# Two-layer transformer decoder with self-attention, cross-attention and routed experts

A Trainium2 kernel in raw Bass, and a series of changes to it. Each change is traced through the code, then its result is given.

The kernel runs two decoder layers over 16 sequences of 56 tokens, each with self-attention, cross-attention over 1500 context positions and gated experts. In cross-attention the tensor engine fills PSUM banks 0 to 2 with three key blocks per slot, transposes exponentiated tiles through banks 3 and 4, accumulates the values product in banks 5 and 6, and uses bank 7 for row-sum reciprocals and, in layer 1, for projections. The vector engine takes maxima and scales outputs, the scalar engine takes exponentials, the two share the copies out of PSUM, and GPSIMD splits operands into high and low parts in `HL`. Views of `HL`, `QO` and the probability buffers are reused between phases and batches. Counting semaphores per layer, such as `m["scores"]`, `m["exp"]`, `m["tr"]` and `m["invc"]`, order all engines, and each group's last products and `sums`, save the last batch's, are issued during the next group's first slot.

## The inputs

The reference program's inputs, by name, type and shape:

~~~text
x: float32 [16, 56, 128]
ctx_1024: float32 [16, 1500, 128]
fside_SxS2_0: float32 [56, 1500]
L0_attn_Wq: float32 [128, 128]
L0_attn_Wk: float32 [128, 128]
L0_attn_Wv: float32 [128, 128]
L0_attn_Wo: float32 [128, 128]
L0_xattn_W_q: float32 [128, 1024]
L0_xattn_W_k: float32 [128, 1024]
L0_xattn_W_v: float32 [128, 1024]
L0_xattn_W_out: float32 [1024, 128]
L0_xattn_b_out: float32 [128]
L0_ffn_gate_w: float32 [128, 8]
L0_ffn_w1: float32 [8, 128, 512]
L0_ffn_w2: float32 [8, 512, 128]
L1_attn_wq_c: float32 [128]
L1_attn_wq_b: float32 [128]
L1_attn_wk_c: float32 [128]
L1_attn_wk_b: float32 [128]
L1_attn_wv_c: float32 [128]
L1_attn_wv_b: float32 [128]
L1_attn_wo_c: float32 [128]
L1_attn_wo_b: float32 [128]
L1_xattn_W_q: float32 [128, 128]
L1_xattn_b_q: float32 [128]
L1_xattn_W_k: float32 [128, 128]
L1_xattn_b_k: float32 [128]
L1_xattn_W_v: float32 [128, 128]
L1_xattn_b_v: float32 [128]
L1_xattn_W_o: float32 [128, 128]
L1_xattn_b_o: float32 [128]
L1_ffn_Wg: float32 [128, 8]
L1_ffn_bg: float32 [8]
L1_ffn_Wt: float32 [128, 1]
L1_ffn_bt: float32 [1]
L1_ffn_W1: float32 [8, 128, 512]
L1_ffn_b1: float32 [8, 512]
L1_ffn_W2: float32 [8, 512, 128]
L1_ffn_b2: float32 [8, 128]
~~~

## The kernel

This version passes the check below. Parts that the changes do not touch are left out, as marked.

~~~python
import math
import numpy as np
import concourse.bass as bass
from concourse import mybir
from contextlib import ExitStack
B, S, D = 16, 56, 128
NTOK = B * S
HALF = NTOK // 2
HB = B // 2
NH = 16
HQ = NH * S
NT = HQ // 128
HD = D // NH
XD = 64
S2 = 1500
KC = 125
NC = S2 // KC
KB = 500
NKB = S2 // KB
E = 8
FF = 512
NF = FF // 128
CAP = 2 * S // E
EPS = 1e-5
THRESHOLD = 0.125
TROWS = (128, 2 * S)
GROUPS = ((4, 3), (4, 4))
GA = 4
QUAD = 4 * HD
WCOLS = E + 1
HL_COLS = 4 * S2 + 4 * HQ + 2 * NC * 128 + 6 * 512 + S2 + HQ
CONST_LOADS = 6
SA_LOADS, XA_LOADS, FFN_LOADS = 12, 9, 6 + B
def decoder_kernel(nc, t, out):
    fp32, fp32r = mybir.dt.float32, mybir.dt.float32r
    ALU, ACT, AX = mybir.AluOpType, mybir.ActivationFunctionType, mybir.AxisListType.X
    ctx = ExitStack()
    with ctx:
        def sb(name, shape, dt=fp32):
            return ctx.enter_context(nc.sbuf_tensor(name, shape, dt))
        def sem(name):
            return ctx.enter_context(nc.semaphore(name))
# ... lines 43 to 60 left out
        gate_b = sb("gate_b", [S, WCOLS])
        b1 = sb("b1", [128, 2, E * NF])
        b2 = sb("b2", [128, D])
        X = sb("X", [128, NTOK])
        QO = sb("QO", [128, B, HQ])
        ctxT = sb("ctxT", [128, S2])
        ctxV = sb("ctxV", [128, NC, 128])
        prob = [sb("prob_a", [128, 4, S2]), sb("prob_b", [128, 3, S2])]
        part_max = sb("part_max", [128, 2, NKB])
        neg_max = sb("neg_max", [128, 2 * GA])
        part_sum = sb("part_sum", [128, 2 * GA, NKB])
        row_sum = sb("row_sum", [128, 2 * GA])
        row_inv = sb("row_inv", [128, 2 * GA])
        inv_diag = [sb(f"inv_diag{i}", [128, 4, 128]) for i in range(2)]
        inv_cols = sb("inv_cols", [128, 512])
        pause = sb("pause", [128, 1])
        HL = sb("HL", [128, HL_COLS], fp32r)
        hl_taken = [0]
        def halved(rows, cols):
            at = hl_taken[0]
            hl_taken[0] += cols
            assert hl_taken[0] <= HL_COLS, hl_taken
            return HL[0:rows, at:at + cols]
        kH, kL, qH, qL = ([halved(128, n) for i in range(2)] for n in (S2, S2, HQ, HQ))
        vH, vL = (halved(128, NC * 128).rearrange("p (c d) -> p c d", c=NC) for i in range(2))
        pH, pL = ([halved(128, 512) for i in range(3)] for i in range(2))
        bias_rows = halved(128, S2)
        bias_sel = halved(128, HQ)
        w1 = [ctxT[:, i * FF:(i + 1) * FF] for i in range(2)]
        w2 = [ctxV[:, i * NF:(i + 1) * NF, :] for i in range(2)]
        k_now = vo_fold[:, :, :].rearrange("p h c -> p (h c)")[:, 4 * 128:4 * 128 + S2]
        hl_taken = [0]
        kH_flat, kL_flat = halved(128, S2), halved(128, S2)
        k_quad = [[halved(3 * QUAD, S2) for j in range(4)] for i in range(2)]
        q_quad_diag = [halved(3 * QUAD, HQ) for i in range(2)]
        def tile_prob(l, g, j):
            if l == 1 and g == 1 and j == 3:
                return ctxV[:, :, :].rearrange("p c d -> p (c d)")[0:TROWS[l], 0:S2]
            return prob[g][0:TROWS[l], j, :]
        hidden = prob[0][:, :, 0:NTOK]
        QO_flat = QO[:, :, :].rearrange("p b q -> p (b q)")
        taken = [0]
        def carve(rows, cols):
            at = taken[0]
            taken[0] += cols
            assert taken[0] <= B * HQ
            return QO_flat[0:rows, at:at + cols]
        q_all = carve(128, NTOK)
        out_q = carve(128, B * 4 * S)
        q_quad = carve(3 * QUAD, 4 * NTOK).rearrange("p (j t) -> p j t", j=4)
        q_diag1 = carve(3 * QUAD, HQ)
        wq_quad = carve(128, 4 * 3 * QUAD).rearrange("p (j r c) -> p j r c", j=4, r=3)
        vals = [carve(128, NC * 128).rearrange("p (c d) -> p c d", c=NC) for i in range(2)]
        pT = [carve(128, 512) for i in range(3)]
        taken = [NTOK]
        q_diag = [carve(128, HQ) for i in range(2)]
        k_all = carve(128, NTOK)
        att = carve(128, B * 4 * S)
        wo_quad = carve(128, 4 * 128).rearrange("p (r o) -> p r o", r=4)
        v_flat = carve(S, B * D)
# ... lines 121 to 126 left out
        taken = [0]
        w_blk = carve(128, NTOK).rearrange("p (b s) -> p b s", b=B)
        w_blk_e = carve(128, 2 * NTOK).rearrange("p (a s) -> p a s", a=2)
        w_cols = carve(128, 2 * NTOK).rearrange("p (a s) -> p a s", a=2)
        gate = carve(S, B * WCOLS).rearrange("p (b e) -> p b e", b=B)
        gate2 = carve(S, B * E).rearrange("p (b e) -> p b e", b=B)
# ... lines 133 to 139 left out
        XC, SQ, XN = (prob1[:, i * NTOK:(i + 1) * NTOK] for i in range(3))
# ... lines 141 to 143 left out
        PS = ctx.enter_context(nc.psum_tensor("PS", [128, 8, 512], fp32))
        PSF = PS[:, :, :].rearrange("p a b -> p (a b)")
        def two(bank):
            return PS[:, bank:bank + 2, 0:HALF]
        def halves(x):
            return x.rearrange("p (a b) -> p a b", a=2)
# ... lines 150 to 158 left out
        pool_count = [0]
        names = ("q k v qkv diag wo scores sub exp norm tr vnow trc pv att out").split()
        sa = [{n: sem(f"sa{l}_{n}") for n in names} for l in range(2)]
        fold_mm, fold_ev = sem("fold_mm"), sem("fold_ev")
        bias_split = sem("bias_split")
        names = ("q diag scores mx exp tr trc pv idiag inv invc norm out "
                 "qh trh tra stack kspl vspl kmm kev vmm vev vo wo qp qpa qpd").split()
        xa = [{n: sem(f"xa{l}_{n}") for n in names} for l in range(2)]
# ... lines 167 to 172 left out
            def __init__(self):
                self.count = 0
            def link(self, eng, ins):
                ins.then_inc(dve_step, 1)
                self.count = self.count + 1
                eng.wait_ge(dve_step, self.count)
# ... lines 179 to 194 left out
        def norm_scalar(act, n):
            act.wait_ge(ln_centred, n + 1)
            nc.scalar.activation(SQ[:, :], XC[:, :], ACT.Square).then_inc(ln_squared, 1)
            act.wait_ge(ln_var, n + 1)
            nc.scalar.activation(halves(SQ[:, :]), two(2), ACT.Sqrt, bias=eps[:, 0:1]).then_inc(ln_std, 1)
        def norm_vector(dve, n, chain):
            dve.wait_ge(ln_mean, n + 1)
            nc.vector.tensor_tensor(halves(XC[:, :]), halves(X[:, :]), two(0), ALU.subtract)\
                .then_inc(ln_centred, 1)
            dve.wait_ge(ln_std, n + 1)
            chain.link(dve, nc.vector.reciprocal(SQ[:, :], SQ[:, :]))
            nc.vector.tensor_tensor(XN[:, :], XC[:, :], SQ[:, :], ALU.mult).then_inc(xn_ready, 1)
        def wait_past(eng, signal, b, back):
            if not isinstance(b, int) or b >= back:
                eng.wait_ge(signal, b - (back - 1))
        def live(b):
            return not isinstance(b, int) or 0 <= b < B
        def rounds(eng, step):
            for i in range(4):
                step(i, i % 2)
            with eng.Fori(4, B - 3, 2) as i:
                step(i, 0)
                step(i + 1, 1)
            for i in range(B - 2, B + 2):
                step(i, i % 2)
        def self_tensor(pe, l, n):
# ... lines 221 to 233 left out
            pe.wait_ge(m["qkv"], 3)
            def scores(b, p):
                wait_past(pe, m["sub"], b, 2)
                pe.wait_ge(m["diag"], b + 1)
                for j in range(NT):
                    mm = nc.tensor.matmul(PS[:, p, j * S:(j + 1) * S], q_diag[p][:, j * 128:(j + 1) * 128],
                                          k_all[:, bass.ds(b * S, S)], start=True, stop=True)
                mm.then_inc(m["scores"], 1)
            def turn(b, p):
                pe.wait_ge(m["norm"], b + 1)
                base = (2 + 2 * p) * 512
                for j in range(NT):
                    mm = nc.tensor.transpose(PSF[:, base + j * 128:base + (j + 1) * 128],
                                             sm_p[p][:, j * S:j * S + 128], ident[:, :])
                mm.then_inc(m["tr"], 1)
            def await_values(b):
                pe.wait_ge(m["vnow"], b + 1)
                pe.wait_ge(m["trc"], b + 1)
                wait_past(pe, m["att"], b, 2)
            def values(b, p):
                for j in range(4):
                    r = slice(32 * j, 32 * j + 32)
                    mm = nc.tensor.matmul(PS[r, 6 + p, 0:4 * S], v_now[p][:, r],
                                          sm_pT[p][:, j * 4 * S:(j + 1) * 4 * S], start=True, stop=True)
                mm.then_inc(m["pv"], 1)
            scores(0, 0)
            scores(1, 1)
            def step(i, p):
                if live(i + 2):
                    scores(i + 2, p)
                if live(i - 2):
                    await_values(i - 2)
                if live(i - 1):
                    turn(i - 1, 1 - p)
                if live(i - 2):
                    values(i - 2, p)
# ... lines 270 to 277 left out
        def self_gpsimd(pool, l):
            m = sa[l]
            def diagonal(b, p):
                wait_past(pool, m["scores"], b, 2)
                q = q_all[:, bass.ds(b * S, S)].rearrange("p (a q) -> p a q", a=1)
                nc.gpsimd.tensor_tensor(
                    q_diag[p][:, :].rearrange("p (h q) -> p h q", h=NH), q.broadcast_to([128, NH, S]),
                    head_mask[:, :].rearrange("p (h a) -> p h a", a=1).broadcast_to([128, NH, S]),
                    ALU.mult).then_inc(m["diag"], 1)
# ... lines 287 to 299 left out
        def self_scalar(act, l):
            m = sa[l]
            def exps(b, p):
                act.wait_ge(m["sub"], b + 1)
                wait_past(act, m["norm"], b, 2)
                nc.scalar.activation(sm_d[p][:, :, :], sm_d[p][:, :, :], ACT.Exp).then_inc(m["exp"], 1)
            def copy_probs(b, p):
                act.wait_ge(m["tr"], b + 1)
                wait_past(act, m["pv"], b, 2)
                base = (2 + 2 * p) * 512
                nc.scalar.activation(sm_pT[p][:, 0:HQ], PSF[0:S, base:base + HQ], ACT.Copy).then_inc(m["trc"], 1)
            def take_values(b, p):
                wait_past(act, m["pv"], b, 2)
                nc.scalar.activation(v_now[p][:, :], v_flat[:, bass.ds(b * D, D)], ACT.Copy).then_inc(m["vnow"], 1)
            def copy_out(b, p):
                act.wait_ge(m["pv"], b + 1)
                nc.scalar.activation(att[:, bass.ds(b * 4 * S, 4 * S)], PS[:, 6 + p, 0:4 * S], ACT.Copy)\
                    .then_inc(m["att"], 1)
            act.wait_ge(m["qkv"], 3)
            exps(0, 0)
            def step(i, p):
                if live(i + 1):
                    exps(i + 1, 1 - p)
                if live(i - 2):
                    copy_out(i - 2, p)
                if live(i - 1):
                    take_values(i - 1, 1 - p)
                    copy_probs(i - 1, 1 - p)
            rounds(act, step)
        def self_vector(dve, l, chain):
# ... lines 330 to 359 left out
            def stat(p, k):
                return sm_stat[:, p, k, :]
            def spread(x):
                return x.rearrange("p (j a) -> p j a", a=1).broadcast_to([128, NT, S])
            def centre(b, p):
                dve.wait_ge(m["scores"], b + 1)
                sc = PS[:, p, 0:NT * S].rearrange("p (j k) -> p j k", j=NT)
                chain.link(dve, nc.vector.tensor_reduce(stat(p, 0), sc, AX, ALU.max))
                wait_past(dve, m["norm"], b, 2)
                nc.vector.tensor_tensor(sm_d[p][:, :, :], sc, spread(stat(p, 0)), ALU.subtract)\
                    .then_inc(m["sub"], 1)
            def normalise(b, p):
                dve.wait_ge(m["exp"], b + 1)
                chain.link(dve, nc.vector.tensor_reduce(stat(p, 1), sm_d[p][:, :, :], AX, ALU.add))
                chain.link(dve, nc.vector.reciprocal(stat(p, 2), stat(p, 1)))
                wait_past(dve, m["tr"], b, 2)
                nc.vector.tensor_tensor(sm_p[p][:, 0:NT * S].rearrange("p (j s) -> p j s", j=NT), sm_d[p][:, :, :], spread(stat(p, 2)), ALU.mult)\
                    .then_inc(m["norm"], 1)
            centre(0, 0)
            start = chain.count
            def step(i, p):
                if live(i):
                    chain.count = i * 3 + start
                if live(i + 1):
                    centre(i + 1, 1 - p)
                if live(i):
                    normalise(i, p)
# ... lines 387 to 402 left out
        def fold_scalar(act):
            for k in range(8):
                act.wait_ge(fold_mm, k + 1)
                dst = (qk_fold, vo_fold)[k // 4][:, :, :].rearrange("p (g a) c -> p a g c", a=2)
                nc.scalar.activation(dst[:, k // 2 % 2, 4 * (k % 2):4 * (k % 2) + 4, :],
                                     PS[:, k, :].rearrange("p (h c) -> p h c", h=4), ACT.Copy,
                                     scale=XD ** -0.5 if k < 4 else 1.0).then_inc(fold_ev, 1)
        def bias_vector(dve, chain):
            f, s = prob0[:, 0:S2], prob0[:, S2:S2 + HQ]
            dve.wait_ge(ld_bias, 48)
            nc.vector.tensor_copy(bias_sel, s)
            chain.link(dve, nc.vector.tensor_copy(bias_rows, f))
            nc.vector.tensor_tensor(bias_rows[64:128, :], f[64:128, :], bias_rows[64:128, :].bitcast(fp32),
                                    ALU.subtract).then_inc(bias_split, 1)
        def by_scalar(g, k):
            return k % 3 == 0 or g == 0 and k % 3 == 2
        def slot_chunks(l, s):
            if s < GA:
                return 1, range(3 * s, 3 * s + 3)
            n = NC // GROUPS[l][1]
            return 0, range(n * (s - GA), n * (s - GA) + n)
        def copied(m, b, g, k):
            mine = [(h, c) for h in range(2) for c in range(NC) if by_scalar(h, c) == by_scalar(g, k)]
            return m["tra" if by_scalar(g, k) else "trc"], len(mine) * b + mine.index((g, k)) + 1
        def cross_tensor(pe, l, n):
            m = xa[l]
            tiles = sum(GROUPS[l])
            pe.wait_ge(xn_ready, n + 1)
            if l == 0:
                pe.wait_ge(fold_ev, 8)
                for h in range(NH):
# ... lines 434 to 436 left out
                    for a in range(2):
                        mm = nc.tensor.matmul(PS[:, 2 * p + a, 0:HALF], qk_fold[:, h, :],
                                              XN[:, a * HALF:(a + 1) * HALF], start=True, stop=True)
                    mm.then_inc(m["qp"], 1)
                pe.wait_ge(m["qpa"], NH // 2)
                pe.wait_ge(m["qpd"], NH // 2)
                pe.wait_ge(bias_split, 1)
            else:
                pe.wait_ge(ld_xa, 16 * XA_LOADS)
                pe.wait_ge(m["vo"], 1)
                for j in range(4):
                    for a in range(2):
                        mm = nc.tensor.matmul(PS[0:3 * QUAD, 2 * j + a, 0:HALF],
                                              wq_quad[:, j, :, :].rearrange("p r c -> p (r c)"),
                                              XN[:, a * HALF:(a + 1) * HALF], start=True, stop=True)
                    mm.then_inc(m["qp"], 1)
                pe.wait_ge(m["qpd"], 4)
            def project(b, par, piece):
                if piece == 0:
                    pe.wait_ge(ld_k[1], (b + 1) * 16)
                    wait_past(pe, m["invc"], 2 * b, 4)
                    if not isinstance(b, int) or b:
                        pe.wait_ge(m["vev"], 3 * b)
                if piece == 3:
                    wait_past(pe, m["invc"], 2 * b, 3)
                if piece < 3:
                    if piece:
                        pe.wait_ge(m["kev"], 3 * b + piece)
                    nc.tensor.matmul(PS[:, 7, 0:KB], xa_w[:, 1, :], ctxT[:, piece * KB:(piece + 1) * KB],
                                     start=True, stop=True).then_inc(m["kmm"], 1)
                else:
                    if piece == 3:
                        pe.wait_ge(m["kev"], 3 * b + 3)
                    else:
                        pe.wait_ge(m["vev"], 3 * b + piece - 3)
                    for j in range(4):
                        c = 4 * (piece - 3) + j
                        mm = nc.tensor.matmul(PS[0:KC, 7, j * 128:(j + 1) * 128],
                                              ctxT[:, c * KC:(c + 1) * KC], xa_w[:, 2, :],
                                              start=True, stop=True)
                    mm.then_inc(m["vmm"], 1)
            def scores(b, par, s, j):
                if s == 0 and j == 0:
                    pe.wait_ge(m["q"], 2 * b + 2 if l == 0 else b + 1)
                    if l == 0:
                        pe.wait_ge(m["kspl"], b + 1)
                    else:
                        pe.wait_ge(m["stack"], 12 * 16 * b + 12 * 16)
                rows = slice(s * TROWS[l], (s + 1) * TROWS[l])
                cols = slice(j * KB, (j + 1) * KB)
                dst = PS[0:TROWS[l], j, 0:KB]
                wait_past(pe, m["exp"], NKB * (tiles * b + s) + j, NKB)
                if l == 0:
                    nc.tensor.matmul(dst, qH[par][:, rows], kH[par][:, cols], start=True, stop=False)
                    nc.tensor.matmul(dst, qH[par][:, rows], kL[par][:, cols], start=False, stop=False)
                    nc.tensor.matmul(dst, qL[par][:, rows], kH[par][:, cols], start=False, stop=False)
                    mm = nc.tensor.matmul(dst, bias_sel[:, rows], bias_rows[:, cols], start=False, stop=True)
                else:
                    mm = nc.tensor.matmul(dst, q_quad_diag[par][:, rows], k_quad[par][s % 4][:, cols],
                                          start=True, stop=True)
                mm.then_inc(m["scores"], 1)
            def transposes(b, g, k):
                at = 2 * NC * b + NC * g + k
                size, n = GROUPS[l][g], TROWS[l]
                if k == 0:
                    pe.wait_ge(m["exp"], NKB * (tiles * b + (GA if g == 0 else tiles)))
                if l == 0:
                    wait_past(pe, m["trc"], at, 2)
                elif k >= 2:
                    pe.wait_ge(*copied(m, b, g, k - 2))
                elif g == 1:
                    pe.wait_ge(*copied(m, b, 0, k - 2 + NC))
                elif not isinstance(b, int) or b:
                    pe.wait_ge(*copied(m, b - 1, 1, k - 2 + NC))
                for j in range(size):
                    mm = nc.tensor.transpose(PS[0:KC, 3 + k % 2, j * n:(j + 1) * n],
                                             tile_prob(l, g, j)[:, k * KC:(k + 1) * KC], ident[0:n, 0:n])
                mm.then_inc(m["tr"], 1)
            def product(b, par, g, k):
                at = 2 * NC * b + NC * g + k
                size = GROUPS[l][g]
                if k == 0:
                    wait_past(pe, m["norm"], 2 * b + g, 2)
                if l == 0:
                    if g == 0 and k % 4 == 0:
                        pe.wait_ge(m["vspl"], 3 * b + k // 4 + 1)
                    pe.wait_ge(m["trc"], at + 1)
                    dst, n, p = PS[:, 5 + g, 0:128 * size], 128 * size, k % 3
                    v_hi, v_lo = vH[0:KC, k, :], vL[0:KC, k, :]
                    p_hi, p_lo = pH[p][0:KC, 0:n], pL[p][0:KC, 0:n]
                    nc.tensor.matmul(dst, v_hi, p_hi, start=k == 0, stop=False)
                    nc.tensor.matmul(dst, v_lo, p_hi, start=False, stop=False)
                    mm = nc.tensor.matmul(dst, v_hi, p_lo, start=False, stop=k == NC - 1)
                else:
                    if g == 0 and k == 0:
                        pe.wait_ge(m["vev"], 3 * b + 3)
                    pe.wait_ge(*copied(m, b, g, k))
                    n = TROWS[l]
                    for j in range(4):
                        r = slice(32 * j, 32 * j + 32)
                        mm = nc.tensor.matmul(PS[r, 5 + g, 0:n], vals[par][0:KC, k, r],
                                              pT[k % 3][0:KC, j * n:(j + 1) * n], start=k == 0, stop=k == NC - 1)
                mm.then_inc(m["pv"], 1)
            def sums(b, g):
                size = GROUPS[l][g]
                pe.wait_ge(m["idiag"], 2 * b + g + 1)
                wait_past(pe, m["invc"], 2 * b + g, 1)
                if l == 1 and not (isinstance(b, int) and b + (2 if g else 1) >= B):
                    pe.wait_ge(m["kev" if g else "vev"], 3 * b + (9 if g else 6))
                if l == 0:
                    mm = nc.tensor.matmul(PS[:, 7, 0:128 * size], ones[:, :],
                                          inv_diag[g][:, 0:size, :].rearrange("p a b -> p (a b)"),
                                          start=True, stop=True)
                else:
                    n, cols = TROWS[l], inv_diag[g][:, :, :].rearrange("p a b -> p (a b)")
                    for j in range(4):
                        mm = nc.tensor.matmul(PS[32 * j:32 * j + 32, 7, 0:n], ones[0:n, 0:32],
                                              cols[0:n, j * n:(j + 1) * n], start=True, stop=True)
                mm.then_inc(m["inv"], 1)
            def products(b, par, g, k, first):
                if k >= 2:
                    product(b, par, g, k - 2)
                elif not first:
                    pb, pp, pg = (b, par, 0) if g else (b - 1, 1 - par, 1)
                    product(pb, pp, pg, NC - 2 + k)
                    if k == 1:
                        sums(pb, pg)
            def batch(b, par):
                first = isinstance(b, int) and b == 0
                last = isinstance(b, int) and b == B - 1
                for s in range(tiles):
                    g, ks = slot_chunks(l, s)
                    at = (b, par, 0) if g == 0 else (b - 1, 1 - par, 1)
                    if g == 1 and first:
                        ks = ()
                    mixed = l == 1 and ks and ks[0] > 0
                    scores(b, par, s, 0)
                    if not mixed:
                        scores(b, par, s, 1)
                        scores(b, par, s, 2)
                    for i, k in enumerate(ks):
                        transposes(at[0], g, k)
                        if mixed and i < 2:
                            scores(b, par, s, i + 1)
                        products(*at, k, first and g == 0)
                    if l == 1 and not last and s not in (3, 7):
                        project(b + 1, 1 - par, s if s < 3 else s - 1)
            if l == 1:
                for piece in range(6):
                    project(0, 0, piece)
            batch(0, 0)
            batch(1, 1)
            batch(2, 0)
            with pe.Fori(3, B - 2, 2) as i:
                batch(i, 1)
                batch(i + 1, 0)
            batch(B - 1, 1)
            for k in range(NC):
                transposes(B - 1, 1, k)
                products(B - 1, 1, 1, k, False)
            product(B - 1, 1, 1, NC - 2)
            product(B - 1, 1, 1, NC - 1)
            sums(B - 1, 1)
            pe.wait_ge(m["norm"], 2 * B)
            if l == 1:
                pe.wait_ge(m["wo"], 1)
            parts = NH if l == 0 else 4
            for h in range(parts):
                for a in range(2):
                    if l == 0:
                        x = QO[:, a * HB:(a + 1) * HB, h * S:(h + 1) * S]
                    else:
                        x = out_q.rearrange("p (b q) -> p b q", b=B)[:, a * HB:(a + 1) * HB, h * S:(h + 1) * S]
                    mm = nc.tensor.matmul(PS[:, a, 0:HALF], vo_fold[:, h, :], x,
                                          start=h == 0, stop=h == parts - 1)
            mm.then_inc(m["out"], 1)
        def cross_gpsimd(pool, l):
            m = xa[l]
            tiles = sum(GROUPS[l])
            if l == 1:
                pool.wait_ge(x_ready, 2)
                pool.wait_ge(ld_xa, 16 * XA_LOADS)
                nc.gpsimd.tensor_tensor(
                    vo_fold[:, 0:4, :],
# ... lines 621 to 628 left out
            def once(x):
                o = ones[0:x.shape[0], 0:1]
                if len(x.shape) == 3:
                    o = o.rearrange("p (a b) -> p a b", a=1)
                return o.broadcast_to(list(x.shape))
            def link(ins):
                ins.then_inc(pool_step, 1)
                pool_count[0] = pool_count[0] + 1
                steps[0] += 1
                pool.wait_ge(pool_step, pool_count[0])
            def halve(hi, lo, x, last):
                link(nc.gpsimd.tensor_tensor(hi, x, once(x), ALU.mult))
                nc.gpsimd.tensor_tensor(lo, x, hi.bitcast(fp32), ALU.subtract).then_inc(last, 1)
            def queries(b, par):
                wait_past(pool, m["scores"], NKB * tiles * b, NKB * tiles + 1)
                if l == 0:
                    nc.gpsimd.tensor_copy(qH[par], QO_flat[:, bass.ds(b * HQ, HQ)]).then_inc(m["qh"], 1)
                else:
# ... lines 647 to 651 left out
                    by_tile = q_diag1.rearrange("p (j g c) -> p g j c", j=4, g=2)
                    dst = q_quad_diag[par].rearrange("p (g j c) -> p g j c", g=2, j=4)
                    for g in range(2):
                        ins = nc.gpsimd.tensor_tensor(dst[:, g, :, :], by_tile[:, g, :, :],
                                                      once(by_tile[:, g, :, :]), ALU.mult)
                    link(ins)
                    for g in range(2):
                        low = slice(QUAD, 2 * QUAD)
                        ins = nc.gpsimd.tensor_tensor(dst[low, g, :, :], by_tile[low, g, :, :],
                                                      dst[low, g, :, :].bitcast(fp32), ALU.subtract)
                    ins.then_inc(m["q"], 1)
                    pool.wait_ge(m["q"], b + 1)
            def keys(b, par):
                if l == 0:
                    pool.wait_ge(ld_k[0], (b + 1) * 16)
                    halve(kH[par], kL[par], ctxT[:, :], m["kspl"])
                else:
                    wait_past(pool, m["stack"], 12 * 16 * b, 1)
                    for piece in range(NKB):
                        pool.wait_ge(m["kev"], NKB * b + piece + 1)
                        c = slice(piece * KB, (piece + 1) * KB)
                        halve(kH_flat[:, c], kL_flat[:, c], k_now[:, c], m["kspl"])
                    pool.wait_ge(m["kspl"], NKB * b + NKB)
                    nc.gpsimd.tensor_tensor(pause[:, :], ones[:, 0:1], ones[:, 0:1], ALU.mult)
                    for j in range(4):
                        for r, half in enumerate((kH_flat, kH_flat, kL_flat)):
                            nc.gpsimd.dma_start(k_quad[par][j][r * QUAD:(r + 1) * QUAD, :],
                                                half[j * QUAD:(j + 1) * QUAD, :]).then_inc(m["stack"], 16)
            def context(b):
                pool.wait_ge(ld_v, (b + 1) * 16)
                for i in range(3):
                    wait_past(pool, m["pv"], 2 * NC * b + 4 * i, 9)
                    c = slice(4 * i, 4 * i + 4)
                    halve(vH[0:KC, c, :], vL[0:KC, c, :], ctxV[0:KC, c, :], m["vspl"])
            def batch(b, par):
                if not (isinstance(b, int) and b == B - 1):
                    queries(b + 1, 1 - par)
                    keys(b + 1, 1 - par)
                if l == 0:
                    context(b)
# ... lines 692 to 725 left out
        def cross_scalar(act, l):
            m = xa[l]
            tiles = sum(GROUPS[l])
            if l == 0:
                for h in range(0, NH, 2):
# ... lines 731 to 736 left out
            def keys(b, piece):
                act.wait_ge(m["kmm"], NKB * b + piece + 1)
                if piece == 0:
                    wait_past(act, m["kspl"], NKB * b, 1)
                nc.scalar.activation(k_now[:, piece * KB:(piece + 1) * KB], PS[:, 7, 0:KB], ACT.Identity,
                                     bias=xa_bias[:, 1:2]).then_inc(m["kev"], 1)
            def copy_chunk(b, g, k):
                if l == 1 and not by_scalar(g, k):
                    return
                at = 2 * NC * b + NC * g + k
                n = TROWS[l] * GROUPS[l][g]
                act.wait_ge(m["tr"], at + 1)
                wait_past(act, m["pv"], at, 3)
                if l == 0:
                    nc.scalar.activation(pH[k % 3][0:KC, 0:n], PS[0:KC, 3 + k % 2, 0:n], ACT.Copy)\
                        .then_inc(m["trh"], 1)
                else:
                    nc.scalar.activation(pT[k % 3][0:KC, 0:n], PS[0:KC, 3 + k % 2, 0:n], ACT.Copy)\
                        .then_inc(m["tra"], 1)
            def exps(b, s, j):
                g = 0 if s < GA else 1
                if j == 0:
                    act.wait_ge(m["mx"], tiles * b + s + 1)
                    if s == 0:
                        wait_past(act, m["tr"], 2 * NC * b, 1 + NC)
                    if s == GA:
                        wait_past(act, m["tr"], 2 * NC * b, 1)
                    if s == 0 or s == GA:
                        wait_past(act, m["idiag"], 2 * b + g, 2)
                r = slice(0, TROWS[l])
                nc.scalar.activation(tile_prob(l, g, s - GA * g)[:, j * KB:(j + 1) * KB], PS[r, j, 0:KB], ACT.Exp,
                                     bias=neg_max[r, s:s + 1],
                                     accum_out=part_sum[r, s, j:j + 1]).then_inc(m["exp"], 1)
            def copy_inv(b, g):
                n = 128 * GROUPS[l][g] if l == 0 else TROWS[l]
                act.wait_ge(m["inv"], 2 * b + g + 1)
                wait_past(act, m["norm"], 2 * b + g, 1)
                nc.scalar.activation(inv_cols[:, 0:n], PS[:, 7, 0:n], ACT.Copy).then_inc(m["invc"], 1)
            def chunk(b, g, k, first):
                copy_chunk(b, g, k)
                if k == 1 and not first:
                    copy_inv(*((b, 0) if g else (b - 1, 1)))
            def batch(b, par):
                first = isinstance(b, int) and b == 0
                last = isinstance(b, int) and b == B - 1
                for s in range(tiles):
                    g, ks = slot_chunks(l, s)
                    if g == 0:
                        todo = [(b, 0, k, first) for k in ks]
                    else:
                        todo = [] if first else [(b - 1, 1, k, False) for k in ks]
                    early = 1 if l == 0 else len(todo)
                    for c in todo[:early]:
                        chunk(*c)
                    exps(b, s, 0)
                    for c in todo[early:2]:
                        chunk(*c)
                    exps(b, s, 1)
                    for c in todo[max(early, 2):3]:
                        chunk(*c)
                    exps(b, s, 2)
                    if l == 1 and not last and s < 3:
                        keys(b + 1, s)
                    for c in todo[max(early, 3):]:
                        chunk(*c)
            if l == 1:
                for piece in range(3):
                    keys(0, piece)
            batch(0, 0)
            batch(1, 1)
            batch(2, 0)
            with act.Fori(3, B - 2, 2) as i:
                batch(i, 1)
                batch(i + 1, 0)
            batch(B - 1, 1)
            for k in range(NC):
                chunk(B - 1, 1, k, False)
            copy_inv(B - 1, 1)
        def cross_vector(dve, l, chain):
            m = xa[l]
            tiles = sum(GROUPS[l])
            if l == 0:
                for h in range(1, NH, 2):
                    dve.wait_ge(m["qp"], h + 1)
                    for a in range(2):
                        ins = nc.vector.tensor_copy(
                            QO[:, a * HB:(a + 1) * HB, h * S:(h + 1) * S],
                            PS[:, 2 + a, 0:HALF].rearrange("p (b s) -> p b s", b=HB))
# ... lines 825 to 842 left out
            def maxima(b, s):
                r = slice(0, TROWS[l])
                for j in range(NKB):
                    dve.wait_ge(m["scores"], NKB * (tiles * b + s) + j + 1)
                    ins = nc.vector.tensor_reduce(part_max[r, s % 2, j:j + 1], PS[r, j, 0:KB], AX, ALU.max)
                    if j < NKB - 1:
                        ins.then_inc(dve_step, 1)
                        chain.count = chain.count + 1
                chain.link(dve, ins)
                wait_past(dve, m["exp"], NKB * (tiles * b + s) + NKB - 1, NKB * tiles)
                nc.vector.tensor_reduce(neg_max[r, s:s + 1], part_max[r, s % 2, :], AX, ALU.max, negate=True)\
                    .then_inc(m["mx"], 1)
            def copy_chunk(b, g, k):
                at = 2 * NC * b + NC * g + k
                n = TROWS[l] * GROUPS[l][g]
                if l == 0:
                    dve.wait_ge(m["trh"], at + 1)
                    wait_past(dve, m["pv"], at, 3)
                    nc.vector.tensor_tensor(pL[k % 3][0:KC, 0:n], PS[0:KC, 3 + k % 2, 0:n],
                                            pH[k % 3][0:KC, 0:n].bitcast(fp32), ALU.subtract)\
                        .then_inc(m["trc"], 1)
                elif not by_scalar(g, k):
                    dve.wait_ge(m["tr"], at + 1)
                    wait_past(dve, m["pv"], at, 3)
                    nc.vector.tensor_copy(pT[k % 3][0:KC, 0:n], PS[0:KC, 3 + k % 2, 0:n]).then_inc(m["trc"], 1)
            def reciprocals(b, g):
                n, size = TROWS[l], GROUPS[l][g]
                c, r = slice(GA * g, GA * g + size), slice(0, n)
                dve.wait_ge(m["exp"], NKB * (tiles * b + GA * g + size))
                chain.link(dve, nc.vector.tensor_reduce(row_sum[r, c], part_sum[r, c, :], AX, ALU.add))
                chain.link(dve, nc.vector.reciprocal(row_inv[r, c], row_sum[r, c]))
# ... lines 874 to 880 left out
            def scale_out(b, g):
                dve.wait_ge(m["invc"], 2 * b + g + 1)
                dve.wait_ge(m["pv"], 2 * NC * b + NC * g + NC)
                n = 128 * GROUPS[l][g] if l == 0 else TROWS[l]
                dst = QO_flat[:, bass.ds(b * HQ + g * GA * 128, n)] if l == 0 else \
                    out_q[:, bass.ds(b * 4 * S + g * n, n)]
                nc.vector.tensor_tensor(dst, PS[:, 5 + g, 0:n], inv_cols[:, 0:n], ALU.mult).then_inc(m["norm"], 1)
            def chunk(b, g, k, first):
                copy_chunk(b, g, k)
                if k == 2 and not first:
                    scale_out(*((b, 0) if g else (b - 1, 1)))
                if k == NC - 1:
                    reciprocals(b, g)
            def queries(b, par, part):
                dve.wait_ge(m["qh"], b + 1)
                n = HQ // 2
                c = slice(part * n, part * n + n)
                nc.vector.tensor_tensor(qL[par][:, c], QO_flat[:, bass.ds(b * HQ + part * n, n)],
                                        qH[par][:, c].bitcast(fp32), ALU.subtract).then_inc(m["q"], 1)
            def batch(b, par):
                first = isinstance(b, int) and b == 0
                last = isinstance(b, int) and b == B - 1
                for s in range(tiles):
                    maxima(b, s)
                    g, ks = slot_chunks(l, s)
                    for k in ks:
                        if g == 0:
                            chunk(b, 0, k, first)
                        elif not first:
                            chunk(b - 1, 1, k, False)
                    if l == 0 and s in (1, 2) and not last:
                        queries(b + 1, 1 - par, s - 1)
                    if l == 1 and not last and 3 < s < 7:
                        values(b + 1, 1 - par, s - 4)
# ... lines 915 to 938 left out
        def experts_tensor(pe, l, n):
# ... lines 940 to 957 left out
            def expert(e, par):
                pe.wait_ge(ld_w[l][par], (e // 2 + 1) * 32 if isinstance(e, int) else (e - par) * 16 + 32)
                for f in range(NF):
                    p = f % 2
                    wait_past(pe, m["hact"], NF * e + f, 2)
                    for a in range(2):
                        mm = nc.tensor.matmul(PS[:, 2 * p + a, 0:HALF], w1[par][:, f * 128:(f + 1) * 128],
# ... lines 965 to 977 left out
                for f in range(NF):
                    pe.wait_ge(m["hact"], NF * e + f + 1)
                    for a in range(2):
                        mm = nc.tensor.matmul(PS[:, 4 + a, 0:HALF], w2[par][:, f, :],
# ... lines 982 to 1010 left out
        def experts_scalar(act, l):
# ... lines 1012 to 1018 left out
            def expert(e, par):
                for f in range(NF):
                    act.wait_ge(m["h"], NF * e + f + 1)
                    if f == 0:
                        wait_past(act, m["y"], e, 1)
# ... lines 1024 to 1034 left out
        def experts_vector(dve, l, chain):
            m = ff[l]
            ng = E if l == 0 else WCOLS
            G = gate[:, :, 0:E]
            def per_batch(x):
                return x.rearrange("p (b a) -> p b a", a=1).broadcast_to([S, B, E])
# ... lines 1041 to 1092 left out
            def select(e, par):
                wait_past(dve, m["wmm"], e, 2)
                nc.vector.tensor_scalar(w_blk_e[:, par, :], w_blk[:, :, :].rearrange("p b s -> p (b s)"),
                                        expert_mask[:, bass.ds(e, 1)], None, ALU.mult).then_inc(m["wsel"], 1)
# ... lines 1097 to 1100 left out
            start = chain.count
            def expert(e, par, final=False):
                if not final:
                    select(e + 1, 1 - par)
# ... lines 1105 to 1123 left out
        def _(sp):
# ... lines 1125 to 1134 left out
            sp.dma_start(prob0[64:64 + S, 0:S2], t["fside_SxS2_0"]).then_inc(ld_bias, 16)
            sp.dma_start(prob0[:, S2:S2 + HQ], t["bias_sel"]).then_inc(ld_bias, 16)
            cross_sync(sp, 0)
            experts_sync(sp, 0)
# ... lines 1139 to 1144 left out
        def _(pool):
            pool.wait_ge(ld_const, 16 * CONST_LOADS)
            self_gpsimd(pool, 0)
            cross_gpsimd(pool, 0)
            self_gpsimd(pool, 1)
            cross_gpsimd(pool, 1)
# ... lines 1151 to 1234 left out
def kernel(**inputs):
# ... lines 1236 to 1279 left out
    t = {k[3:]: nc.dram_tensor(k, a.shape, mybir.dt.from_np(a.dtype), kind="ExternalInput").ap()
         for k, a in arrays.items()}
    out = nc.dram_tensor("out_0", (D, NTOK), mybir.dt.float32, kind="ExternalOutput").ap()
# ... lines 1283 to 1287 left out
~~~

## The check

Each version is built for the chip and then run in the instruction-level simulator with its race detector on. The run must end, and the outputs must be finite and agree with the reference within bounds. A version can fail by a data race (a PSUM bank conflict among them), a semaphore race, a deadlock, NaN or inf, wrong values, a read of memory that it has not written, or a refusal by the build. The simulator fills memory that was never written with NaN and refuses most reads of bytes that still belong to an earlier tile.

## Change 1, to the kernel above

~~~diff
--- before.py
+++ after.py
@@ -475,26 +475,27 @@
                                               ctxT[:, c * KC:(c + 1) * KC], xa_w[:, 2, :],
                                               start=True, stop=True)
                     mm.then_inc(m["vmm"], 1)
-            def scores(b, par, s, j):
-                if s == 0 and j == 0:
+            def scores(b, par, s):
+                if s == 0:
                     pe.wait_ge(m["q"], 2 * b + 2 if l == 0 else b + 1)
                     if l == 0:
                         pe.wait_ge(m["kspl"], b + 1)
                     else:
                         pe.wait_ge(m["stack"], 12 * 16 * b + 12 * 16)
                 rows = slice(s * TROWS[l], (s + 1) * TROWS[l])
-                cols = slice(j * KB, (j + 1) * KB)
-                dst = PS[0:TROWS[l], j, 0:KB]
-                wait_past(pe, m["exp"], NKB * (tiles * b + s) + j, NKB)
-                if l == 0:
+                for j in range(NKB):
+                    cols = slice(j * KB, (j + 1) * KB)
+                    dst = PS[0:TROWS[l], j, 0:KB]
+                    wait_past(pe, m["exp"], NKB * (tiles * b + s) + j, NKB)
+                    if l == 1:
+                        nc.tensor.matmul(dst, q_quad_diag[par][:, rows], k_quad[par][s % 4][:, cols],
+                                         start=True, stop=True).then_inc(m["scores"], 1)
+                        continue
                     nc.tensor.matmul(dst, qH[par][:, rows], kH[par][:, cols], start=True, stop=False)
                     nc.tensor.matmul(dst, qH[par][:, rows], kL[par][:, cols], start=False, stop=False)
                     nc.tensor.matmul(dst, qL[par][:, rows], kH[par][:, cols], start=False, stop=False)
-                    mm = nc.tensor.matmul(dst, bias_sel[:, rows], bias_rows[:, cols], start=False, stop=True)
-                else:
-                    mm = nc.tensor.matmul(dst, q_quad_diag[par][:, rows], k_quad[par][s % 4][:, cols],
-                                          start=True, stop=True)
-                mm.then_inc(m["scores"], 1)
+                    nc.tensor.matmul(dst, bias_sel[:, rows], bias_rows[:, cols], start=False, stop=True)\
+                        .then_inc(m["scores"], 1)
             def transposes(b, g, k):
                 at = 2 * NC * b + NC * g + k
                 size, n = GROUPS[l][g], TROWS[l]
@@ -553,7 +554,8 @@
                         mm = nc.tensor.matmul(PS[32 * j:32 * j + 32, 7, 0:n], ones[0:n, 0:32],
                                               cols[0:n, j * n:(j + 1) * n], start=True, stop=True)
                 mm.then_inc(m["inv"], 1)
-            def products(b, par, g, k, first):
+            def chunk(b, par, g, k, first):
+                transposes(b, g, k)
                 if k >= 2:
                     product(b, par, g, k - 2)
                 elif not first:
@@ -565,20 +567,13 @@
                 first = isinstance(b, int) and b == 0
                 last = isinstance(b, int) and b == B - 1
                 for s in range(tiles):
+                    scores(b, par, s)
                     g, ks = slot_chunks(l, s)
-                    at = (b, par, 0) if g == 0 else (b - 1, 1 - par, 1)
-                    if g == 1 and first:
-                        ks = ()
-                    mixed = l == 1 and ks and ks[0] > 0
-                    scores(b, par, s, 0)
-                    if not mixed:
-                        scores(b, par, s, 1)
-                        scores(b, par, s, 2)
-                    for i, k in enumerate(ks):
-                        transposes(at[0], g, k)
-                        if mixed and i < 2:
-                            scores(b, par, s, i + 1)
-                        products(*at, k, first and g == 0)
+                    for k in ks:
+                        if g == 0:
+                            chunk(b, par, 0, k, first)
+                        elif not first:
+                            chunk(b - 1, 1 - par, 1, k, False)
                     if l == 1 and not last and s not in (3, 7):
                         project(b + 1, 1 - par, s if s < 3 else s - 1)
             if l == 1:
@@ -592,8 +587,7 @@
                 batch(i + 1, 0)
             batch(B - 1, 1)
             for k in range(NC):
-                transposes(B - 1, 1, k)
-                products(B - 1, 1, 1, k, False)
+                chunk(B - 1, 1, 1, k, False)
             product(B - 1, 1, 1, NC - 2)
             product(B - 1, 1, 1, NC - 1)
             sums(B - 1, 1)
@@ -785,19 +779,19 @@
                         todo = [(b, 0, k, first) for k in ks]
                     else:
                         todo = [] if first else [(b - 1, 1, k, False) for k in ks]
-                    early = 1 if l == 0 else len(todo)
-                    for c in todo[:early]:
+                    between = (2, 3) if l == 0 else (2, 2)
+                    for c in todo[:1]:
                         chunk(*c)
                     exps(b, s, 0)
-                    for c in todo[early:2]:
+                    for c in todo[1:between[0]]:
                         chunk(*c)
                     exps(b, s, 1)
-                    for c in todo[max(early, 2):3]:
+                    for c in todo[between[0]:between[1]]:
                         chunk(*c)
                     exps(b, s, 2)
                     if l == 1 and not last and s < 3:
                         keys(b + 1, s)
-                    for c in todo[max(early, 3):]:
+                    for c in todo[between[1]:]:
                         chunk(*c)
             if l == 1:
                 for piece in range(3):
~~~

The change makes `scores` issue all three key blocks of a slot before that slot's transposes and products on the tensor engine, and for `l == 1` places the scalar engine's chunk copies between its `exps` calls. Two things are to be checked: whether every wait on `m["exp"]`, `m["tr"]` and `m["inv"]` can be met in the new orders, and whether `m["scores"]` rises once per key block for both layers.

For `l == 0`, `between = (2, 3)` keeps the scalar order and the tensor order is unaltered. For `l == 1`, `scores` waits for `m["exp"]` at `3 * (8 * b + s) + j - 2`, which ends with `exps(b, s - 1, 2)`. Ahead of that call in slot s - 1 stand two `exps` and that slot's first two chunks, whose transposes were issued before slot s, with `copy_inv` in slots 0 and 4. The first chunk's copy waits for `m["tr"]` from a transpose that follows the slot's scores and needs no `exps` of its own slot. In slot 0, `copy_inv(b - 1, 0)` needs `m["inv"]` from `sums`, issued behind products 10 and 11, whose copies belong to slot 7. Slot 4 repeats this with copies from slot 3. Every wait points backwards.

For `l == 1` the `q_quad_diag` matmul carries `.then_inc(m["scores"], 1)` before `continue`. For `l == 0` control falls through to four accumulating matmuls, and the `bias_sel` one with `stop=True` carries the increment. Three trips give three increments, which `maxima` awaits at `NKB * (tiles * b + s) + j + 1`.

Verdict: it passes the check.

Result: the version passed the check.

## Change 2, on top of change 1

~~~diff
--- before.py
+++ after.py
@@ -494,8 +494,11 @@
                     nc.tensor.matmul(dst, qH[par][:, rows], kH[par][:, cols], start=True, stop=False)
                     nc.tensor.matmul(dst, qH[par][:, rows], kL[par][:, cols], start=False, stop=False)
                     nc.tensor.matmul(dst, qL[par][:, rows], kH[par][:, cols], start=False, stop=False)
-                    nc.tensor.matmul(dst, bias_sel[:, rows], bias_rows[:, cols], start=False, stop=True)\
-                        .then_inc(m["scores"], 1)
+                    mm = nc.tensor.matmul(dst, bias_sel[:, rows], bias_rows[:, cols], start=False, stop=True)
+                else:
+                    mm = nc.tensor.matmul(dst, q_quad_diag[par][:, rows], k_quad[par][s % 4][:, cols],
+                                          start=True, stop=True)
+                mm.then_inc(m["scores"], 1)
             def transposes(b, g, k):
                 at = 2 * NC * b + NC * g + k
                 size, n = GROUPS[l][g], TROWS[l]
~~~

The change assigns the `bias_sel` matmul in `scores` to `mm`, adds an `else` branch with a `q_quad_diag` matmul, and puts one `mm.then_inc(m["scores"], 1)` after it. Two things are to be checked: whether the matmul under `else` runs only for the layer and key blocks whose scores it computes, and whether `m["scores"]` rises by `NKB` per slot in both layers, as `maxima` expects.

The new `else:` stands in the column of `for j in range(NKB):`, not of `if l == 1:`. It therefore belongs to the loop, and `continue` does not suppress it. After three trips its body runs once, in both layers, with `j` left at 2. In layer 0, batch 0, slot 0, it reads `q_quad_diag[0][:, 0:128]`.

In the second carving of `HL`, two flat views take 3000 columns and eight `k_quad` views 12000, so this slice is columns 15000 to 15127. In the first carving `pL` starts at 14192, and `pL[1]` holds 14704 to 15215. Layer 0 fills `pL` in the vector engine's `copy_chunk`, first reached after `maxima(0, 0)`. That waits for `m["scores"]` at 1, and this very matmul carries the first increment. The matmul reads `HL` columns that were never written.

The count is a second fault: layer 0 gains one increment per slot and layer 1 four, where `maxima` expects three. It is met later, since the increment follows the read.

Verdict: it reads memory that it has not written, or goes out of bounds.

Result: the version read memory that it had not written, or went out of bounds.

~~~text
RuntimeError: Attempt to read data for sbuf tensor HL (id: 44) accessed memory that's uninitialized
~~~

## Change 3, to the kernel above

~~~diff
--- before.py
+++ after.py
@@ -569,16 +569,27 @@
                     at = (b, par, 0) if g == 0 else (b - 1, 1 - par, 1)
                     if g == 1 and first:
                         ks = ()
-                    mixed = l == 1 and ks and ks[0] > 0
+                    skip = first and g == 0
                     scores(b, par, s, 0)
-                    if not mixed:
+                    if l == 0 or not ks:
                         scores(b, par, s, 1)
                         scores(b, par, s, 2)
-                    for i, k in enumerate(ks):
-                        transposes(at[0], g, k)
-                        if mixed and i < 2:
-                            scores(b, par, s, i + 1)
-                        products(*at, k, first and g == 0)
+                        for k in ks:
+                            transposes(at[0], g, k)
+                            products(*at, k, skip)
+                    elif ks[0] > 0:
+                        for i, k in enumerate(ks):
+                            transposes(at[0], g, k)
+                            if i < 2:
+                                scores(b, par, s, i + 1)
+                            products(*at, k, skip)
+                    else:
+                        for k in range(2):
+                            products(*at, k, skip)
+                            scores(b, par, s, k + 1)
+                        for k in ks:
+                            transposes(at[0], g, k)
+                        products(*at, 2, skip)
                     if l == 1 and not last and s not in (3, 7):
                         project(b + 1, 1 - par, s if s < 3 else s - 1)
             if l == 1:
@@ -773,8 +784,10 @@
                 wait_past(act, m["norm"], 2 * b + g, 1)
                 nc.scalar.activation(inv_cols[:, 0:n], PS[:, 7, 0:n], ACT.Copy).then_inc(m["invc"], 1)
             def chunk(b, g, k, first):
+                if l == 1 and k == 0 and not first:
+                    copy_inv(*((b, 0) if g else (b - 1, 1)))
                 copy_chunk(b, g, k)
-                if k == 1 and not first:
+                if l == 0 and k == 1 and not first:
                     copy_inv(*((b, 0) if g else (b - 1, 1)))
             def batch(b, par):
                 first = isinstance(b, int) and b == 0
@@ -785,7 +798,7 @@
                         todo = [(b, 0, k, first) for k in ks]
                     else:
                         todo = [] if first else [(b - 1, 1, k, False) for k in ks]
-                    early = 1 if l == 0 else len(todo)
+                    early = 3 if l == 1 and ks[0] > 0 else 1
                     for c in todo[:early]:
                         chunk(*c)
                     exps(b, s, 0)
~~~

For `l == 1` slots starting at chunk 0, the change issues pending products and `sums` between the scores, ahead of the transposes, and moves the scalar engine's `copy_inv` before the chunk 0 copy, with `exps` interleaved. Two things are to be checked: whether `sums` can complete without any copy queued behind `copy_inv`, and whether three consecutive `transposes` reuse banks 3 and 4 only after those banks are copied.

In slot 0 the tensor engine now issues score block 0, product 10 of `(b - 1, 0)`, block 1, product 11, `sums`, block 2, then the transposes. Product 10 needs a vector copy and product 11 a scalar copy, both from slot 7, where `early` is 3. `sums` waits for `m["invc"]` at `2 * (b - 1)`, the preceding group, and for `m["vev"]` at `3 * b + 3`, from projections in slots 4 to 6. Besides `m["q"]` and `m["stack"]` from GPSIMD, the scores need only `exps` of slot 7. So `copy_inv` gets `m["inv"]` with chunk 0 still uncopied. In slot 4, products 10 and 11 of group 1 need vector copies from slot 3, and `m["kev"]` at `3 * b + 6` comes from `keys` in slots 0 to 2. The final loop keeps its order and reaches `sums` before transpose 2, the first to need chunk 0's copy.

Transposes 0, 1 and 2 write banks 3, 4 and 3. The first two wait through `copied` for chunks 10 and 11. The third waits for chunk 0's scalar copy, which needs transpose 0 and product 9, both already issued. Its wait thus protects bank 3 and is met before product 0.

Verdict: it passes the check.

Result: the version passed the check.

## Change 4, to the kernel above

~~~diff
--- before.py
+++ after.py
@@ -773,8 +773,10 @@
                 wait_past(act, m["norm"], 2 * b + g, 1)
                 nc.scalar.activation(inv_cols[:, 0:n], PS[:, 7, 0:n], ACT.Copy).then_inc(m["invc"], 1)
             def chunk(b, g, k, first):
+                if l == 1 and k == 0 and not first:
+                    copy_inv(*((b, 0) if g else (b - 1, 1)))
                 copy_chunk(b, g, k)
-                if k == 1 and not first:
+                if l == 0 and k == 1 and not first:
                     copy_inv(*((b, 0) if g else (b - 1, 1)))
             def batch(b, par):
                 first = isinstance(b, int) and b == 0
@@ -785,7 +787,7 @@
                         todo = [(b, 0, k, first) for k in ks]
                     else:
                         todo = [] if first else [(b - 1, 1, k, False) for k in ks]
-                    early = 1 if l == 0 else len(todo)
+                    early = 3 if l == 1 and ks[0] > 0 else 1
                     for c in todo[:early]:
                         chunk(*c)
                     exps(b, s, 0)
~~~

For `l == 1`, the change runs the scalar engine's `copy_inv` before the chunk 0 copy and interleaves `exps` with the copies in slots starting at chunk 0, leaving the tensor engine's order alone. Two things are to be checked: whether the tensor engine reaches `sums` without needing the chunk 0 copy, and whether `exps` issued before chunks 1 and 2 overwrites no `tile_prob` data still to be transposed.

The tensor engine's slot 0 for `l == 1` issues three score blocks, transpose 0, product 10 of `(b - 1, 0)`, transpose 1, product 11, then `sums`. The scores need `exps` of slot 7. Transposes 0 and 1 use banks 3 and 4 and wait through `copied` for chunks 10 and 11, copied in slot 7 by the vector and scalar engines. Products 10 and 11 read those same copies. Chunk 0's copy is first needed by transpose 2, issued after `sums`, so `copy_inv` ahead of that copy gets its `m["inv"]`. Slot 4 and, without the scores, the final loop have the same sequence.

In slot 0, `exps` writes group 0's tiles in `prob[0]`, while the pending transposes read group 1's in `prob[1]` and `ctxV`. Its wait on `m["tr"]` at `24 * b - 12` covers all transposes of `(b - 1, 0)`. In slot 4, `exps` writes group 1's tiles after `m["tr"]` reaches `24 * b`, which covers `(b - 1, 1)`, while the transposes there read `prob[0]`. No pending tile is overwritten.

Verdict: it passes the check.

Result: the version passed the check.
